# Linear attention with a residual, then a capacity-limited mixture of experts

A Trainium2 kernel in raw Bass, and a series of changes to it. Each change is traced through the code, then its result is given.

The kernel normalizes tokens, projects and combines q, k and v, adds a residual, and writes that residual both to `out` and, after a second normalization, with gate weights to `table`. A digit-by-digit threshold search picks `CAP` tokens per expert, and one-hot matmuls turn the choice into `index`; the asserts and the 20 gathers give `E = 8`, `LAST = 2`, `NC = 3`, and the explicit `up_chunk` calls give `HC = 4`. For each expert, GpSimd gathers rows into `xg`, the tensor engine transposes them and runs `up` and `down`, the scalar engine applies Gelu into a half of `hid`, and the vector engine weighs the result into `y`. GpSimd then scatters `y` into `out` with accumulating DMAs, one expert after another. Explicit semaphores order the engines, among them `gathered`, `xgT_done`, `xgT_ready`, `h_done`, `h_ready`, `y_done`, `y_ready` and `added`.

## The inputs

The reference program's inputs, by name, type and shape:

~~~text
x: float32 [8, 16, 16, 128]
L0_conv_w_qkv: float32 [128, 384]
L0_conv_q_gamma: float32 [16]
L0_conv_q_beta: float32 [16]
L0_conv_k_gamma: float32 [16]
L0_conv_k_beta: float32 [16]
L0_ffn_gate_w: float32 [8, 128]
L0_ffn_gate_b: float32 [8]
L0_ffn_w1: float32 [8, 128, 512]
L0_ffn_b1: float32 [8, 512]
L0_ffn_w2: float32 [8, 512, 128]
L0_ffn_b2: float32 [8, 128]
~~~

## The kernel

This version passes the check below. Parts that the changes do not touch are left out, as marked.

~~~python
from contextlib import ExitStack
import numpy as np
import concourse.bass as bass
from concourse import mybir
F32 = mybir.dt.float32
F16 = mybir.dt.float16
BF16 = mybir.dt.bfloat16
I32 = mybir.dt.int32
U16 = mybir.dt.uint16
U32 = mybir.dt.uint32
ALU = mybir.AluOpType
ACT = mybir.ActivationFunctionType
AX = mybir.AxisListType.X
P = 128
HEADS, DH = 8, 16
TOPK = 2
CAP_FACTOR = 1.2
LN_C_EPS, LN_H_EPS, LN_T_EPS = 1e-6, 1e-5, 1e-5
UPPER_DIGITS = (3, 3, 4, 4)
LOWER_DIGITS = (3, 3, 3, 3, 4)
def build(nc, x, w_qkv, q_gamma, q_beta, k_gamma, k_beta, gate_w, gate_b, w1, b1, w2, b2, out):
    B, L, W, C = x.shape
    N = L * W
    T = B * N
    E, _, HID = w1.shape
    NT = T // P
    TPB = N // P
    HC = HID // P
    CAP = int(CAP_FACTOR * T / E)
    CHUNKS = [(c * P, min(P, CAP - c * P)) for c in range(-(-CAP // P))]
    NC = len(CHUNKS)
    LAST, HALF = NC - 1, P // 2
    assert CHUNKS[LAST][1] <= HALF and E % 2 == 0
    TE = NT * E
    ROW = C + E
    MAJ = 16
    SUB = P // MAJ
    CM = NC * SUB
    ROUNDS = [(half, sum(ds[i + 1:]), d) for half, ds in enumerate((UPPER_DIGITS, LOWER_DIGITS)) for i, d in enumerate(ds)]
    NR = len(ROUNDS)
    CAND = 2 ** max(d for _, _, d in ROUNDS) - 1
    CUTS = (0, 3 * NT // 8, 3 * NT // 4, NT)
    GATHERS_AFTER = (13, 2, 2, 1, 2,)
    X_PARTS = [(0, 1), (1, 2), (2, B // 2), (B // 2, B)]
    def part_of(b):
        return next(n for n, (_, end) in enumerate(X_PARTS) if b < end)
    assert C == P and TE == P and HEADS * DH == C
    x_d = x.rearrange("b l w c -> (b l w) c").rearrange("(t p) c -> p t c", p=P)
    out_rows = out.rearrange("b l w c -> (b l w) c")
    out_d = out_rows.rearrange("(t p) c -> p t c", p=P)
    table = nc.dram_tensor("table", [T, ROW], F32, kind="Internal").ap()
    table_d = table.rearrange("(t p) c -> p t c", p=P)
    with ExitStack() as ctx:
        def sb(name, shape, dt=F32):
            return ctx.enter_context(nc.sbuf_tensor(name, shape, dt))
        def sem(name):
            return ctx.enter_context(nc.semaphore(name))
        x_sb = sb("x_sb", [P, NT, C])
        wqkv = sb("wqkv", [C, 3 * C])
        vecs = sb("vecs", [P, 4, DH])
        gate_rows = sb("gate_rows", [E, C])
        gate_bias = sb("gate_bias", [P, E])
        b1_rows = sb("b1_rows", [E * HC, P])
        b2_sb = sb("b2_sb", [P, E, C])
        w1_sb = sb("w1_sb", [C, E, HID])
        w2_sb = sb("w2_sb", [P, E, HC, C])
        ident = sb("ident", [P, P])
        ones = sb("ones", [P, P])
        head_mask = sb("head_mask", [P, P])
        head_mean = sb("head_mean", [P, P])
        upto = sb("upto", [P, P], BF16)
        warm_rhs = sb("warm_rhs", [P, 512], BF16)
        ones16 = sb("ones16", [P, P], BF16)
        token_id = sb("token_id", [P, NT])
        iota_maj = sb("iota_maj", [P, MAJ])
        iota_cm = sb("iota_cm", [P, CM])
        digits = sb("digits", [P, CAND, E])
        tile_run = sb("tile_run", [P, 2, E, NT])
        expert_run = sb("expert_run", [P, TE])
        spread = sb("spread", [MAJ, SUB, P], F16)
        eps = sb("eps", [P, 2])
        zero1 = sb("zero1", [P, 1])
        col_mean = sb("col_mean", [P, P])
        w_h = sb("w_h", [C, 3 * C])
        w_c = sb("w_c", [C, 3 * C])
        w_sum = sb("w_sum", [C, 2 * HEADS])
        vec_rows = sb("vec_rows", [P, 4, HEADS, DH])
        head_mean_q = sb("head_mean_q", [P, P])
        qbeta_mat = sb("qbeta_mat", [P, P])
        stat = sb("stat", [P, NT, 6])
        mv = sb("mv", [P, NT, 2])
        eps_var = sb("eps_var", [P, NT])
        std = sb("std", [P, NT])
        rstd = sb("rstd", [P, NT])
        xT = sb("xT", [C, T])
        q_work = sb("q_work", [P, 2, T])
        qT, qsqT = q_work[:, 0, :], q_work[:, 1, :]
        kv = sb("kv", [P, NT, 2 * C])
# ... lines 99 to 118 left out
        gateT = sb("gateT", [C, E])
        b1T = sb("b1T", [P, E * HC])
        logit = sb("logit", [P, NT, E])
        shifted = sb("shifted", [P, NT, E])
# ... lines 123 to 157 left out
        grid = sb("grid", [MAJ, E, CM], F16)
        index = sb("index", [P, E, NC + 1], U32)
        PAIR_ROWS = 2 * LAST + 1
        xg = kv[:, :, :].rearrange("p t c -> p (t c)")[:, 0:E // 2 * PAIR_ROWS * ROW].rearrange(
            "p (g n r) -> p g n r", g=E // 2, n=PAIR_ROWS)
        gelu_first = sb("gelu_first", [P, 1])
        xgT = sb("xgT", [C, 2, CAP])
        hid = sb("hid", [P, 2, HC, CAP])
        wb2 = sb("wb2", [P, 2, NC, C])
        y = q_work[:, :, :].rearrange("p a t -> p (a t)")[:, 0:E * NC * C].rearrange(
            "p (e n c) -> p e n c", e=E, n=NC)
        banks = [ctx.enter_context(nc.psum_tensor(f"bank{i}", [P, 512], F32)) for i in range(8)]
        ps_T, ps_q, ps_kv, ps_d, ps_o, ps_T1, ps_qss, misc = banks
# ... lines 171 to 203 left out
        gathered = [sem(f"gathered{e}") for e in range(E)]
        xgT_done, xgT_ready, h_done, h_ready, y_done, y_ready = (
            sem("xgT_done"), sem("xgT_ready"), sem("h_done"), sem("h_ready"), sem("y_done"), sem("y_ready"))
        table_out, out_init = sem("table_out"), sem("out_init")
        added = [sem(f"added{e}") for e in range(E)]
        block = ctx.enter_context(nc.Block())
        def img(b):
            return slice(b * TPB, (b + 1) * TPB)
        def cols(b):
            return slice(b * N, (b + 1) * N)
        def xg_chunk(e, c):
            if c < LAST:
                return xg[:, e // 2, e % 2 * LAST + c, :]
            at = e % 2 * HALF
            return xg[at:at + CHUNKS[LAST][1], e // 2, 2 * LAST, :]
        STEPS = B + 5
        def live(b):
            return 0 <= b < B
        @block.sync
        def _(sp):
            for n, (b0, b1_) in enumerate(X_PARTS):
                part = slice(b0 * TPB, b1_ * TPB)
                sp.dma_start(x_sb[:, part, :], x_d[:, part, :]).then_inc(x_in[n], 16)
                if n == 0:
                    sp.dma_start(wqkv[:, :], w_qkv).then_inc(wqkv_in, 16)
                if n == 1:
                    for k, v in enumerate((q_gamma, q_beta, k_gamma, k_beta)):
                        sp.dma_start(vecs[:, k, :], v.partition_broadcast(P)).then_inc(vecs_in, 16)
                    sp.dma_start(gate_rows[:, :], gate_w).then_inc(gate_in, 16)
            sp.dma_start(gate_bias[:, :], gate_b.partition_broadcast(P)).then_inc(gate_in, 16)
            sp.dma_start(b1_rows[:, :], b1.rearrange("e (c p) -> (e c) p", p=P)).then_inc(b_in, 16)
            sp.dma_start(w1_sb[:, :, :], w1.rearrange("e c h -> c e h")).then_inc(w1_in, 16)
            sp.dma_start(w2_sb[:, :, :, :].rearrange("p e c d -> p (e c) d"),
                         w2.rearrange("e (c p) d -> p (e c) d", p=P)).then_inc(w2_in, 16)
            sp.dma_start(b2_sb[:, :, :].rearrange("p e c -> p (e c)"),
                         b2.rearrange("e c -> (e c)").partition_broadcast(P)).then_inc(b_in, 16)
            for b in range(B):
                sp.wait_ge(x1_ready, b + 1)
                sp.dma_start(out_d[:, img(b), :], x1[:, img(b), :]).then_inc(out_init, 16)
            sp.wait_ge(x2_ready, NT)
            sp.wait_ge(routed_ready, 1)
            sp.dma_start(table_d, rows[:, :, :]).then_inc(table_out, 16)
            sp.wait_ge(out_init, 16 * B)
            sp.wait_ge(table_out, 16)
            for e in range(E):
                sp.wait_ge(added[e], 16 * NC)
        @block.gpsimd
        def _(pool):
            steps = [0]
            def link(ins):
                steps[0] += 1
                ins.then_inc(pool_step, 1)
                pool.wait_ge(pool_step, steps[0])
# ... lines 257 to 271 left out
            def late_constants():
                link(pool.memset(upto[:, :], 0.0))
                pool.affine_select(out=upto[:, :], in_=upto[:, :], compare_op=ALU.is_ge, fill=-1.0,
                                   base=0, pattern=[[1, P]], channel_multiplier=-1)
                pool.memset(ones16[:, :], 1.0)
                pool.memset(tile_run[:, :, :, :], 1.0)
                pool.memset(best[:, :, 0, :], 0.0)
                pool.memset(expert_run[:, :], 1.0)
                pool.iota(digits[:, :, :], [[1, CAND], [0, E]], base=1, channel_multiplier=0, allow_small_or_imprecise_dtypes=True)
                pool.iota(token_id[:, :], [[P, NT]], base=0, channel_multiplier=1, allow_small_or_imprecise_dtypes=True)
                pool.iota(iota_maj[:, :], [[1, MAJ]], base=0, channel_multiplier=0, allow_small_or_imprecise_dtypes=True)
                pool.iota(iota_cm[:, :], [[1, CM]], base=0, channel_multiplier=0, allow_small_or_imprecise_dtypes=True)
                link(pool.memset(spread[:, :, :], 0.0))
                pool.memset(tile_run[:, :, :, 0:1], 0.0)
                pool.memset(expert_run[:, :].rearrange("p (t e) -> p t e", e=E)[:, :, 0:1], 0.0)
                pool.affine_select(out=spread[:, :, :], in_=spread[:, :, :], compare_op=ALU.not_equal, fill=1.0,
                                   base=0, pattern=[[-MAJ, SUB], [1, P]], channel_multiplier=-1).then_inc(const_ready, 1)
            def scale_k(b):
                def by_head(a):
                    return a.rearrange("p t (h d) -> p t h d", d=DH)
                pool.wait_ge(kv_copied, 4 * b + 2)
                pool.wait_ge(kqrstd_ready, b + 1)
                if b == 0:
                    pool.wait_ge(vec_ready, 1)
                link(pool.tensor_tensor(by_head(kn[:, img(b), :]), by_head(kv[:, img(b), 0:C]),
                                        kq_rstd[:, img(b), 0, :].unsqueeze(3).broadcast_to([P, TPB, HEADS, DH]), ALU.mult))
                pool.tensor_tensor(kn[:, img(b), :], kn[:, img(b), :],
                                   vec_rows[:, 2, :, :].rearrange("p h d -> p (h d)").unsqueeze(1).broadcast_to([P, TPB, C]),
                                   ALU.mult).then_inc(kn_ready, 1)
            def residual(b):
                pool.wait_ge(o_used, b + 1)
                pool.tensor_tensor(x1[:, img(b), :], att[:, img(b), :], xb[:, img(b), :], ALU.add).then_inc(x1_ready, 1)
            for s in range(STEPS):
                if live(s - 3):
                    residual(s - 3)
                if live(s - 1):
                    scale_k(s - 1)
            late_constants()
            def gather(e, c):
                pool.wait_ge(index_ready, e + 1)
                if c < LAST:
                    pool.indirect_dma_start(
                        out=xg_chunk(e, c), out_offset=None, in_=table,
                        in_offset=bass.IndirectOffsetOnAxis(ap=index[:, e, c:c + 1], axis=0)).then_inc(gathered[e], 16)
                else:
                    n = HALF + CHUNKS[LAST][1]
                    pool.indirect_dma_start(
                        out=xg[0:n, e // 2, 2 * LAST, :], out_offset=None, in_=table,
                        in_offset=bass.IndirectOffsetOnAxis(ap=index[0:n, e, NC:NC + 1], axis=0)
                    ).then_inc(pair_gathered[e // 2], 16)
            def scatter(e):
                if e == 0:
                    pool.wait_ge(out_init, 16 * B)
                else:
                    pool.wait_ge(added[e - 1], 16 * NC)
                for c, (_, n) in enumerate(CHUNKS):
                    pool.wait_ge(y_ready, NC * e + c + 1)
                    pool.indirect_dma_start(
                        out=out_rows, out_offset=bass.IndirectOffsetOnAxis(ap=index[0:n, e, c:c + 1], axis=0),
                        in_=y[0:n, e, c, :], in_offset=None, compute_op=ALU.add).then_inc(added[e], 16)
            pool.wait_ge(table_out, 16)
            order = []
            for e in range(0, E, 2):
                order += [(e, c) for c in range(LAST)] + [(e + 1, LAST)] + [(e + 1, c) for c in range(LAST)]
            assert sum(GATHERS_AFTER) == len(order)
            done = 0
            for e in range(-1, E):
                if e >= 0:
                    scatter(e)
                n = GATHERS_AFTER[e + 1] if e + 1 < len(GATHERS_AFTER) else 0
                for next_e, c in order[done:done + n]:
                    gather(next_e, c)
                done += n
        @block.scalar
        def _(act):
            def copy_xT(b):
                act.wait_ge(T_done, b + 1)
                act.activation(xT[:, cols(b)], ps_T[:, 0:N], ACT.Copy).then_inc(T_copied, 1)
            def token_std(b):
                act.wait_ge(var_ready, b + 1)
                act.activation(std[:, img(b)], mv[:, img(b), 1], ACT.Sqrt, bias=eps[:, 0:1]).then_inc(std_ready, 1)
            act.wait_ge(const_ready, 1)
            token_std(0)
            copy_xT(0)
            for s in range(STEPS):
                if live(s + 1):
                    copy_xT(s + 1)
                if live(s - 1):
                    act.wait_ge(kqvar_ready, s)
                    act.activation(kq_std[:, img(s - 1), :, :], kq_var[:, img(s - 1), :, :], ACT.Sqrt,
                                   bias=zero1[:, :]).then_inc(kqstd_ready, 1)
                if live(s):
                    act.wait_ge(q_done, s + 1)
                    act.activation(qsqT[:, cols(s)], ps_q[:, 0:N], ACT.Square).then_inc(q_copied, 1)
                    act.activation(qT[:, cols(s)], ps_q[:, 0:N], ACT.Copy).then_inc(q_copied, 1)
                    src = ps_kv[:, :].rearrange("p (t c) -> p t c", t=TPB)
                    act.wait_ge(kv_done, s + 1)
                    act.activation(ksq[:, img(s), :], src[:, :, 0:C], ACT.Square).then_inc(kv_copied, 1)
                    act.activation(kv[:, img(s), 0:C], src[:, :, 0:C], ACT.Copy).then_inc(kv_copied, 1)
                    act.wait_ge(rstd_ready, s + 1)
                    for i in range(TPB):
                        t = s * TPB + i
                        act.activation(kv[:, t, C:2 * C], src[:, i, C:2 * C], ACT.Copy,
                                       scale=rstd[:, t:t + 1]).then_inc(kv_copied, 1)
                if live(s + 1):
                    token_std(s + 1)
                if live(s - 4):
                    act.wait_ge(T1_done, s - 3)
                    act.activation(x1T[:, cols(s - 4)], ps_T1[:, 0:N], ACT.Copy).then_inc(T1_copied, 1)
            act.wait_ge(var2_ready, 1)
            act.activation(std2[:, :], mv2[:, :, 1], ACT.Sqrt, bias=eps[:, 1:2]).then_inc(std2_ready, 1)
            act.wait_ge(shifted_ready, 1)
            act.activation(expd[:, :, :], shifted[:, :, :], ACT.Exp).then_inc(exp_ready, 1)
            act.wait_ge(shift2_ready, 1)
            for t in range(NT):
                act.activation(rows[:, t, 0:C], x1[:, t, :], ACT.Identity, bias=shift2[:, t:t + 1],
                               scale=rstd2[:, t:t + 1]).then_inc(x2_ready, 1)
            def tokens_in(e):
                act.wait_ge(xgT_done, e + 1)
                act.activation(xgT[:, e % 2, :], ps_x[:, 0:CAP], ACT.Copy).then_inc(xgT_ready, 1)
            act.activation(gelu_first[:, :], eps[:, 0:1], ACT.Gelu)
            tokens_in(0)
            for e in range(E):
                if e == 1:
                    tokens_in(1)
                for c in range(HC):
                    act.wait_ge(h_done, HC * e + c + 1)
                    if e >= 2 and c == 0:
                        act.wait_ge(y_done, NC * (e - 1))
                    act.activation(hid[:, e % 2, c, :], ps_h[c][:, 0:CAP], ACT.Gelu,
                                   bias=b1T[:, e * HC + c:e * HC + c + 1]).then_inc(h_ready, 1)
        @block.vector
        def _(dve):
            steps = [0]
            def link(ins):
                steps[0] += 1
                ins.then_inc(dve_step, 1)
                dve.wait_ge(dve_step, steps[0])
            def stats(b):
                dve.wait_ge(x_in[part_of(b)], 16)
                for t in range(b * TPB, (b + 1) * TPB):
                    ins = dve.bn_stats(stat[:, t, :], x_sb[:, t, :])
                link(ins)
                for t in range(b * TPB, (b + 1) * TPB):
                    ins = dve.bn_aggr(mv[:, t, :], stat[:, t, :])
                ins.then_inc(var_ready, 1)
            def stats_rest(b):
                dve.wait_ge(var_ready, b + 1)
                dve.tensor_scalar(eps_var[:, img(b)], mv[:, img(b), 1], LN_C_EPS, LN_H_EPS, ALU.add, ALU.mult)
                dve.wait_ge(std_ready, b + 1)
                dve.reciprocal(rstd[:, img(b)], std[:, img(b)]).then_inc(rstd_ready, 1)
# ... lines 423 to 496 left out
            def per_tile(s):
                return s[:, :].unsqueeze(2).broadcast_to([P, NT, E])
# ... lines 499 to 526 left out
            for r, (half, shift, d) in enumerate(ROUNDS):
# ... lines 528 to 550 left out
                if r == 2:
                    dve.wait_ge(b1T_done, 1)
                    dve.tensor_copy(b1T[:, :], ps_T[:, 0:E * HC])
                dve.wait_ge(summed, r + 1)
                link(dve.scalar_tensor_tensor(best[:, r + half, 1:1 + n, :],
                                              ps_cnt[:, 0:n * E].rearrange("p (n e) -> p n e", e=E), CAP - 0.5,
                                              cand[:, r % 2, 0:n, :], ALU.is_ge, ALU.mult))
                link(dve.tensor_reduce(best[:, r + half + 1, 0, :], best[:, r + half, 0:1 + n, :].rearrange("p n e -> p e n"),
                                       AX, ALU.max))
            link(dve.tensor_copy(thr_lower[:, :], best[:, NR + 1, 0, :]))
            link(dve.tensor_tensor(thr[:, :], thr_lower[:, :], thr_upper[:, :], ALU.bitwise_or))
            weight = g3[:, :, :].rearrange("p t e -> p e t")
            threshold = thr[:, :].bitcast(F32).unsqueeze(2).broadcast_to([P, E, NT])
            dve.tensor_tensor(member[:, 0], weight, threshold, ALU.is_gt)
            link(dve.tensor_tensor(member[:, 1], weight, threshold, ALU.is_equal))
            dve.tensor_tensor_scan(members[:, :, :, :].rearrange("p k e t -> p (k e t)"),
                                   tile_run[:, :, :, :].rearrange("p k e t -> p (k e t)"),
                                   member[:, :, :, :].rearrange("p k e t -> p (k e t)"), 0.0,
                                   ALU.mult, ALU.add).then_inc(member_ready, 1)
            dve.wait_ge(run_done, 1)
            run = ps_run.rearrange("p (k e t) -> p k e t", k=2, e=E)
            places = need[:, :].unsqueeze(2).broadcast_to([P, E, NT])
            link(dve.tensor_scalar(need[:, :], ps_total, -1.0, float(CAP), ALU.mult, ALU.add))
            dve.tensor_tensor(fits[:, :, :], run[:, 1], places, ALU.is_le)
            link(dve.tensor_tensor(capped[:, :, :], run[:, 1], places, ALU.min))
            dve.tensor_tensor(fits[:, :, :], fits[:, :, :], member[:, 1], ALU.mult)
            link(dve.tensor_tensor(pos[:, :, :], capped[:, :, :], run[:, 0], ALU.add))
            link(dve.tensor_tensor(taken[:, :, :], fits[:, :, :], member[:, 0], ALU.add))
            link(dve.tensor_tensor(pos[:, :, :], pos[:, :, :], taken[:, :, :], ALU.mult))
            link(dve.tensor_scalar(slot[:, :], pos[:, :, :].rearrange("p e t -> p (e t)"), 1.0, None, ALU.subtract))
            dve.tensor_scalar(maj[:, :], slot[:, :], MAJ - 1, None, ALU.bitwise_and)
            link(dve.tensor_scalar(cm[:, :], slot[:, :], MAJ.bit_length() - 1, None, ALU.logical_shift_right))
            def col(a, e, n):
                return a[:, e * NT:(e + 1) * NT].unsqueeze(2).broadcast_to([P, NT, n])
            def onehot_cm(e):
                dve.tensor_tensor(oh_cm[:, e], col(cm, e, CM), iota_cm[:, :].unsqueeze(1).broadcast_to([P, NT, CM]),
                                  ALU.is_equal)
            def onehot_maj(e):
                link(dve.tensor_tensor(oh_maj[:, e], col(maj, e, MAJ),
                                       iota_maj[:, :].unsqueeze(1).broadcast_to([P, NT, MAJ]), ALU.is_equal))
            def onehot_tok(e):
                dve.tensor_tensor(oh_tok[:, e], oh_maj[:, e], token_id[:, :].unsqueeze(2).broadcast_to([P, NT, MAJ]),
                                  ALU.mult).then_inc(onehot_ready, 1)
            def copy_grid(e):
                dve.wait_ge(grid_done, e + 1)
                dve.tensor_copy(grid[:, e, :], ps_grid[0:MAJ, 0:CM]).then_inc(grid_ready, 1)
            def copy_index(e):
                dve.wait_ge(index_done, e + 1)
                n = NC + e % 2
                dve.tensor_copy(index[:, e, 0:n], ps_grid[:, 64:64 + n]).then_inc(index_ready, 1)
            def tokens_in(e):
                dve.wait_ge(xgT_done, e + 1)
                if e >= 2:
                    dve.wait_ge(h_done, HC * (e - 1))
                dve.tensor_copy(xgT[:, e % 2, :], ps_x[:, 0:CAP]).then_inc(xgT_ready, 1)
            def weigh_bias(e):
                at, last = e % 2 * HALF, CHUNKS[LAST][1]
                tail = slice(at, at + last)
                mine = slice(e % 2 * LAST, (e % 2 + 1) * LAST)
                dve.wait_ge(xgT_done, e + 1)
                if e >= 2:
                    dve.wait_ge(y_ready, NC * (e - 1))
                dve.tensor_tensor(wb2[:, e % 2, 0:LAST, :], b2_sb[:, e, :].unsqueeze(1).broadcast_to([P, LAST, C]),
                                  xg[:, e // 2, mine, C + e:C + e + 1].broadcast_to([P, LAST, C]), ALU.mult)
                link(dve.tensor_scalar(wb2[tail, e % 2, LAST, :], b2_sb[tail, e, :], xg[tail, e // 2, 2 * LAST, C + e:C + e + 1],
                                       None, ALU.mult))
            def tokens_out(e):
                for c, (_, n) in enumerate(CHUNKS):
                    at = e % 2 * HALF if c == LAST else 0
                    own = slice(at, at + n)
                    dve.wait_ge(y_done, NC * e + c + 1)
                    dve.scalar_tensor_tensor(y[0:n, e, c, :], ps_ys[(NC * e + c) % 2][own, 0:C],
                                             xg_chunk(e, c)[:, C + e:C + e + 1], wb2[own, e % 2, c, :],
                                             ALU.mult, ALU.add).then_inc(y_ready, 1)
            onehot_cm(0)
            onehot_maj(0)
            onehot_tok(0)
            for e in range(E):
                if e + 1 < E:
                    onehot_cm(e + 1)
                    onehot_maj(e + 1)
                copy_grid(e)
                if e + 1 < E:
                    onehot_tok(e + 1)
                copy_index(e)
                if e == E - 3:
                    dve.wait_ge(b_in, 32)
                    weigh_bias(0)
                    tokens_out(0)
                    weigh_bias(1)
            for e in range(1, E):
                if e + 1 < E:
                    tokens_in(e + 1)
                tokens_out(e)
                if e + 1 < E:
                    weigh_bias(e + 1)
        @block.tensor
        def _(pe):
            vr = vec_rows[:, :, :, :].rearrange("p k h d -> p k (h d)")
            def keep_warm(bank, times, width=512):
                for _ in range(times):
                    pe.matmul(bank[:, 0:width], warm_rhs[:, 0:P], warm_rhs[:, 0:width], start=True, stop=True)
            def transpose_x(b):
                pe.wait_ge(x_in[part_of(b)], 16)
                if b == 0:
                    pe.wait_ge(ident_ready, 1)
                else:
                    pe.wait_ge(T_copied, b)
                for i in range(TPB):
                    ins = pe.transpose(ps_T[:, i * P:(i + 1) * P], x_sb[:, b * TPB + i, :], ident[:, :])
                ins.then_inc(T_done, 1)
            def project(b):
                pe.wait_ge(T_copied, b + 1)
                if b == 0:
                    pe.wait_ge(wc_ready, 1)
                else:
                    pe.wait_ge(q_copied, 2 * b)
                pe.matmul(ps_q[:, 0:N], w_c[:, 0:C], xT[:, cols(b)], start=True, stop=True).then_inc(q_done, 1)
                if b >= 1:
                    pe.wait_ge(kv_copied, 4 * b)
                for i in range(TPB):
                    t = b * TPB + i
                    ins = pe.matmul(ps_kv[:, i * 2 * C:(i + 1) * 2 * C], xT[:, t * P:(t + 1) * P],
                                    w_c[:, C:3 * C], start=True, stop=True)
                ins.then_inc(kv_done, 1)
            def sum_q(b):
                pe.wait_ge(q_copied, 2 * b + 1)
                if b == 0:
                    pe.wait_ge(const_ready, 1)
                else:
                    pe.wait_ge(kqvar_ready, b)
                for i in range(TPB):
                    t = b * TPB + i
                    ins = pe.matmul(ps_qss[:, i * HEADS:(i + 1) * HEADS], qsqT[:, t * P:(t + 1) * P],
                                    head_mask[:, ::DH], start=True, stop=True)
                ins.then_inc(qss_done, 1)
            def correlate(b):
                pe.wait_ge(kn_ready, b + 1)
                pe.wait_ge(kv_copied, 4 * (b + 1))
                if b >= 1:
                    pe.wait_ge(dots_ready, b)
                for i in range(TPB):
                    t = b * TPB + i
                    pe.matmul(ps_d[:, 0:P], vr[:, 3, :], kv[:, t, C:2 * C], start=(i == 0), stop=False)
                for i in range(TPB):
                    t = b * TPB + i
                    ins = pe.matmul(ps_d[:, 0:P], kn[:, t, :], kv[:, t, C:2 * C], start=False, stop=(i == TPB - 1))
                ins.then_inc(d_done, 1)
            def attend(b):
                pe.wait_ge(q_copied, 2 * (b + 1))
                pe.wait_ge(dots_ready, b + 1)
                if b >= 1:
                    pe.wait_ge(o_used, b)
                for i in range(TPB):
                    t = b * TPB + i
                    pe.matmul(ps_o[:, i * P:(i + 1) * P], qT[:, t * P:(t + 1) * P], dots_q[:, b, :],
                              start=True, stop=True)
                pe.matmul(ps_o[:, TPB * P:TPB * P + P], qbeta_mat[:, :], dots_b[:, b, :],
                          start=True, stop=True).then_inc(o_done, 1)
            def transpose_x1(b):
                pe.wait_ge(x1_ready, b + 1)
                if b >= 1:
                    pe.wait_ge(T1_copied, b)
                for i in range(TPB):
                    ins = pe.transpose(ps_T1[:, i * P:(i + 1) * P], x1[:, b * TPB + i, :], ident[:, :])
                ins.then_inc(T1_done, 1)
            def gate(b):
                pe.wait_ge(T1_copied, b + 1)
                for i in range(TPB):
                    t = b * TPB + i
                    ins = pe.matmul(ps_logit[:, t * E:(t + 1) * E], x1T[:, t * P:(t + 1) * P], gateT[:, :],
                                    start=True, stop=True)
                ins.then_inc(logit_done, 1)
# ... lines 724 to 751 left out
            pe.wait_ge(b_in, 32)
            pe.transpose(ps_T[:, 0:E * HC], b1_rows[:, :], ident[0:E * HC, 0:E * HC]).then_inc(b1T_done, 1)
            keep_warm(ps_kv, 20)
            pe.wait_ge(const_ready, 2)
            for r, (_, _, d) in enumerate(ROUNDS):
                n = 2 ** d - 1
                for part, (t0, t1) in enumerate(zip(CUTS, CUTS[1:])):
                    pe.wait_ge(compared, (len(CUTS) - 1) * r + part + 1)
                    for t in range(t0, t1):
                        ins = pe.matmul(ps_cnt[:, 0:n * E], ones16[:, :], hits[:, r % 2, 0:n, t, :],
                                        start=(t == 0), stop=(t == NT - 1))
                ins.then_inc(summed, 1)
                keep_warm(ps_kv, 6, 2 * P)
            pe.wait_ge(member_ready, 1)
            pe.matmul(ps_run, upto[:, :], member[:, :, :, :].rearrange("p k e t -> p (k e t)"), start=True, stop=False)
            pe.matmul(ps_run, ones16[:, :], members[:, :, :, :].rearrange("p k e t -> p (k e t)"), start=False, stop=True)
            pe.matmul(ps_total, ones16[:, :], members[:, 0, :, NT - 1], start=True, stop=True).then_inc(run_done, 1)
            keep_warm(ps_kv, 4, 2 * P)
            def find_tokens(e):
                pe.wait_ge(onehot_ready, e + 1)
                if e >= 1:
                    pe.wait_ge(index_ready, e)
                for t in range(NT):
                    ins = pe.matmul(ps_grid[0:MAJ, 0:CM], oh_tok[:, e, t, :], oh_cm[:, e, t, :],
                                    start=(t == 0), stop=(t == NT - 1))
                ins.then_inc(grid_done, 1)
            def spread_tokens(e):
                pe.wait_ge(grid_ready, e + 1)
                by_chunk = grid[:, e, :].rearrange("a (c b) -> a c b", b=SUB)
                for b in range(SUB):
                    ins = pe.matmul(ps_grid[:, 64:64 + NC], spread[:, b, :], by_chunk[:, :, b],
                                    start=(b == 0), stop=(b == SUB - 1))
                half = slice(e % 2 * HALF, (e % 2 + 1) * HALF)
                for b in range(SUB // 2):
                    ins = pe.matmul(ps_grid[half, 64 + NC:64 + NC + 1], spread[:, b, 0:HALF], by_chunk[:, LAST:NC, b],
                                    start=(b == 0), stop=(b == SUB // 2 - 1))
                ins.then_inc(index_done, 1)
            def tokens_in(e):
                pe.wait_ge(gathered[e], 16 * LAST)
                pe.wait_ge(pair_gathered[e // 2], 16)
                if e >= 1:
                    pe.wait_ge(xgT_ready, e)
                for c, (at, n) in enumerate(CHUNKS):
                    rows_at = e % 2 * HALF if c == LAST else 0
                    own = slice(rows_at, rows_at + n)
                    ins = pe.transpose(ps_x[:, at:at + n], xg_chunk(e, c)[:, 0:C], ident[own, own])
                ins.then_inc(xgT_done, 1)
            def up_chunk(e, c):
                if e >= 1:
                    pe.wait_ge(h_ready, HC * (e - 1) + c + 1)
                pe.matmul(ps_h[c][:, 0:CAP], w1_sb[:, e, c * P:(c + 1) * P], xgT[:, e % 2, :],
                          start=True, stop=True).then_inc(h_done, 1)
            def up(e):
                pe.wait_ge(xgT_ready, e + 1)
                for c in range(HC):
                    up_chunk(e, c)
            def down_chunk(e, k):
                if NC * e + k >= 2:
                    pe.wait_ge(y_ready, NC * e + k - 1)
                at, n = CHUNKS[k]
                y_at = e % 2 * HALF if k == LAST else 0
                for c in range(HC):
                    if k == 0:
                        pe.wait_ge(h_ready, HC * e + c + 1)
                    ins = pe.matmul(ps_ys[(NC * e + k) % 2][y_at:y_at + n, 0:C], hid[:, e % 2, c, at:at + n],
                                    w2_sb[:, e, c, :], start=(c == 0), stop=(c == HC - 1))
                ins.then_inc(y_done, 1)
            def down(e):
                for k in range(NC):
                    down_chunk(e, k)
            def look_up(e0, e1):
                for e in range(e0, e1):
                    find_tokens(e)
                    keep_warm(ps_kv, 2)
                    spread_tokens(e)
                    keep_warm(ps_kv, 2)
            early = E // 2
            look_up(0, early)
            tokens_in(0)
            pe.wait_ge(w1_in, 16)
            pe.wait_ge(w2_in, 16)
            pe.wait_ge(xgT_ready, 1)
            up_chunk(0, 0)
            up_chunk(0, 1)
            find_tokens(early)
            up_chunk(0, 2)
            spread_tokens(early)
            up_chunk(0, 3)
            find_tokens(early + 1)
            tokens_in(1)
            spread_tokens(early + 1)
            down(0)
            find_tokens(early + 2)
            pe.wait_ge(xgT_ready, 2)
            up_chunk(1, 0)
            up_chunk(1, 1)
            spread_tokens(early + 2)
            up_chunk(1, 2)
            up_chunk(1, 3)
            tokens_in(2)
            find_tokens(early + 3)
            down_chunk(1, 0)
            spread_tokens(early + 3)
            down_chunk(1, 1)
            down_chunk(1, 2)
            for e in range(2, E):
                up(e)
                if e + 1 < E:
                    tokens_in(e + 1)
                down(e)
_INS = ['x', 'L0_conv_w_qkv', 'L0_conv_q_gamma', 'L0_conv_q_beta', 'L0_conv_k_gamma', 'L0_conv_k_beta',
        'L0_ffn_gate_w', 'L0_ffn_gate_b', 'L0_ffn_w1', 'L0_ffn_b1', 'L0_ffn_w2', 'L0_ffn_b2']
def kernel(**inputs):
    import numpy as _np
    import concourse.bacc as _bacc
    from concourse import mybir as _mybir
    from concourse.bass_utils import run_bass_kernel_spmd as _run
    nc = _bacc.Bacc("TRN2", target_bir_lowering=False, num_devices=1)
    arrays, args = {}, []
    for name in _INS:
        a = _np.ascontiguousarray(inputs[name])
        arrays[f"in_{name}_dram"] = a
        args.append(nc.dram_tensor(f"in_{name}_dram", a.shape, _mybir.dt.from_np(a.dtype), kind="ExternalInput").ap())
    shape = inputs['x'].shape
    out = nc.dram_tensor("out_0_dram", shape, _mybir.dt.float32, kind="ExternalOutput").ap()
    build(nc, *args, out)
    r = _run(nc, [arrays], core_ids=[0])
    return r.results[0]["out_0_dram"]
~~~

## The check

Each version is built for the chip and then run in the instruction-level simulator with its race detector on. The run must end, and the outputs must be finite and agree with the reference within bounds. A version can fail by a data race (a PSUM bank conflict among them), a semaphore race, a deadlock, NaN or inf, wrong values, a read of memory that it has not written, or a refusal by the build. The simulator fills memory that was never written with NaN and refuses most reads of bytes that still belong to an earlier tile.

## Change 1, to the kernel above

~~~diff
--- before.py
+++ after.py
@@ -806,6 +806,8 @@
                 for c in range(HC):
                     up_chunk(e, c)
             def down_chunk(e, k):
+                if k == 0:
+                    pe.wait_ge(h_ready, HC * (e + 1))
                 if NC * e + k >= 2:
                     pe.wait_ge(y_ready, NC * e + k - 1)
                 at, n = CHUNKS[k]
@@ -846,18 +848,16 @@
             up_chunk(1, 0)
             up_chunk(1, 1)
             spread_tokens(early + 2)
+            find_tokens(early + 3)
             up_chunk(1, 2)
             up_chunk(1, 3)
+            spread_tokens(early + 3)
             tokens_in(2)
-            find_tokens(early + 3)
-            down_chunk(1, 0)
-            spread_tokens(early + 3)
-            down_chunk(1, 1)
-            down_chunk(1, 2)
-            for e in range(2, E):
-                up(e)
+            for e in range(1, E):
                 if e + 1 < E:
-                    tokens_in(e + 1)
+                    up(e + 1)
+                if e + 2 < E:
+                    tokens_in(e + 2)
                 down(e)
 _INS = ['x', 'L0_conv_w_qkv', 'L0_conv_q_gamma', 'L0_conv_q_beta', 'L0_conv_k_gamma', 'L0_conv_k_beta',
         'L0_ffn_gate_w', 'L0_ffn_gate_b', 'L0_ffn_w1', 'L0_ffn_b1', 'L0_ffn_w2', 'L0_ffn_b2']
~~~

The change reorders the tensor engine's tail so that `up(e + 1)` and `tokens_in(e + 2)` are issued before `down(e)`, which first waits for `h_ready` to reach `HC * (e + 1)`. Two things are to be checked: whether every wait in `up(e + 1)` and `tokens_in(e + 2)` can be met before `down(e)` runs, and whether each half of `hid` is rewritten only after its `down` has read it.

`up(e + 1)` waits for `xgT_ready` at `e + 2`, posted by the vector engine's `tokens_in(e + 1)`. Ahead of that copy stand `tokens_out(e - 1)` and `weigh_bias(e)`, which need `down(e - 1)` and transposes already issued. `up_chunk(e + 1, c)` waits for `h_ready` at 4e + c + 1, from Gelus of expert e, which need `up(e)` and the `down` calls through e - 2. For `tokens_in(e + 2)`, the last gathers for experts 5, 6 and 7 follow `scatter(0)`, `scatter(2)` and `scatter(3)`. They are needed in trips 3, 4 and 5, after `down(0)`, `down(2)` and `down(3)`. No wait leads to `down(e)`. The earlier `find_tokens(7)` waits for `onehot_ready` at 8 and `index_ready` at 7, which need `spread_tokens(6)` and, through `tokens_out(0)` on the vector queue, `down(0)`; both are issued before it.

The Gelus of expert e write `hid[:, e % 2, c, :]`, last read by `down(e - 2)`. The scalar engine first executes `act.wait_ge(y_done, NC * (e - 1))`. Each expert adds 3, on the last matmul of each chunk, and the Trainium skill's TensorE page says matmuls complete in program order. So `down(e - 2)` has finished reading. `down(e)` itself waits for the Gelus of expert e, whose `up(e)` came a trip earlier or, for e = 1, before the loop, and for `y_ready`, posted from chunks already issued.

Verdict: it passes the check.

Result: the version passed the check.

## Change 2, to the kernel above

~~~diff
--- before.py
+++ after.py
@@ -324,8 +324,8 @@
                     pool.wait_ge(out_init, 16 * B)
                 else:
                     pool.wait_ge(added[e - 1], 16 * NC)
+                pool.wait_ge(y_ready, e + 1)
                 for c, (_, n) in enumerate(CHUNKS):
-                    pool.wait_ge(y_ready, NC * e + c + 1)
                     pool.indirect_dma_start(
                         out=out_rows, out_offset=bass.IndirectOffsetOnAxis(ap=index[0:n, e, c:c + 1], axis=0),
                         in_=y[0:n, e, c, :], in_offset=None, compute_op=ALU.add).then_inc(added[e], 16)
~~~

The change replaces the per-chunk wait on `y_ready` in `scatter(e)` with one wait for `e + 1`, placed before the chunk loop. Two things are to be checked: whether `y_ready` at `e + 1` means that `tokens_out(e)` has written all `NC` chunks of `y` that the scatter reads, and whether the waits on `out_init` and `added[e - 1]` still order the accumulations into `out_rows`.

`tokens_out(e)` writes `NC` = 3 chunks of `y`, and each `scalar_tensor_tensor` ends with `.then_inc(y_ready, 1)`. Expert e is therefore complete at `y_ready` = 3(e + 1), and its chunk c at 3e + c + 1. The new line `pool.wait_ge(y_ready, e + 1)` asks for 1 when e = 0, which the write of chunk 0 alone satisfies.

The loop in `scatter(0)` then issues all three DMAs without another wait. The second reads `y[0:n, 0, 1, :]`, part of `q_work`, while the vector engine's write of that chunk still has only `dve.wait_ge(y_done, NC * e + c + 1)`, here 2, in front of it. The vector engine never waits on `added[0]`, so the write is not ordered after the DMA's read either. The DMA can take bytes that `tokens_out(0)` has not produced. Chunk 2 has the same gap, one DMA later.

The waits `pool.wait_ge(out_init, 16 * B)` and `pool.wait_ge(added[e - 1], 16 * NC)` are unchanged and still order the accumulations after the stores to `out` and between experts. They say nothing about `y`, so the read and the write of chunk 1 race.

Verdict: it fails with a data race.

Result: the version failed with a data race.

~~~text
RaceCondition: Single-core race (core 0)
WRITE(q_work) without proper synchronization with prior op READ(q_work) that updates added0 to 32, but this WRITE only waited on added0 >= 0. The prior op is SDMA packets on SWDGE queue 0 (qPoolDynamic) engines 0,1,2,3,4,5,6,7,8,9,10,11,12,13,14,15 (#14 on engine 0).
Prior Instruction I-251 :  PL DMACopy out=[dt.float32@out_0_dram_set:[[128, 2048], [1, 128]]] in=[dt.float32@q_work_set+128:[[4096, 128], [1, 128]], dt.uint32@index_set+1:[[32, 128], [1, 1]], R[Pool_last_index_249]] queue=qPoolDynamic mode=Copy oob_is_err=True cce_op=AluOpType.add single_packet=False ant_dge_precooked=False  update:S[added0]+=16
[cut]
~~~

## Change 3, on top of change 1

~~~diff
--- before.py
+++ after.py
@@ -40,7 +40,7 @@
     NR = len(ROUNDS)
     CAND = 2 ** max(d for _, _, d in ROUNDS) - 1
     CUTS = (0, 3 * NT // 8, 3 * NT // 4, NT)
-    GATHERS_AFTER = (13, 2, 2, 1, 2,)
+    GATHERS_AFTER = (12, 2, 2, 2, 2,)
     X_PARTS = [(0, 1), (1, 2), (2, B // 2), (B // 2, B)]
     def part_of(b):
         return next(n for n, (_, end) in enumerate(X_PARTS) if b < end)
@@ -608,8 +608,6 @@
                 tail = slice(at, at + last)
                 mine = slice(e % 2 * LAST, (e % 2 + 1) * LAST)
                 dve.wait_ge(xgT_done, e + 1)
-                if e >= 2:
-                    dve.wait_ge(y_ready, NC * (e - 1))
                 dve.tensor_tensor(wb2[:, e % 2, 0:LAST, :], b2_sb[:, e, :].unsqueeze(1).broadcast_to([P, LAST, C]),
                                   xg[:, e // 2, mine, C + e:C + e + 1].broadcast_to([P, LAST, C]), ALU.mult)
                 link(dve.tensor_scalar(wb2[tail, e % 2, LAST, :], b2_sb[tail, e, :], xg[tail, e // 2, 2 * LAST, C + e:C + e + 1],
~~~

The change moves one gather from the initial batch to after `scatter(2)`, shifting those between, and removes the `y_ready` wait from `weigh_bias`. Two things are to be checked: whether each gather is issued after a `scatter` that can finish before the `tokens_in` needing its rows, and whether `tokens_out(e - 2)` has finished reading its half of `wb2` before `weigh_bias(e)` writes it.

`order` holds five gathers per pair of experts, and `(12, 2, 2, 2, 2,)` issues entries 0 to 11 first, then 12 and 13, 14 and 15, 16 and 17, 18 and 19 after `scatter(0)` to `scatter(3)`. Expert 4 waits for entry 12, its pair's shared tail; expert 5 for 14; expert 6 for 17; expert 7 for 19. The tensor engine reaches those `tokens_in` calls in trips 2, 3, 4 and 5, ahead of that trip's `down`. They rest on `scatter(0)`, `scatter(1)`, `scatter(2)` and `scatter(3)`, hence on `down(0)` to `down(3)`, each issued in an earlier trip or before the loop.

On the vector queue `weigh_bias(e)` follows `tokens_out(e - 1)`, whose chunk 1 waits for `y_done` at 3(e - 1) + 2. `down_chunk(e - 1, 1)` posts that value only after `y_ready` has reached 3(e - 1), which counts all three chunks of every expert through e - 2. For `weigh_bias(2)` this means `y_ready` at 3, so `tokens_out(0)` is complete. The reads of that half of `wb2` are thus finished through a semaphore chain that does not use the removed wait.

Verdict: it passes the check.

Result: the version passed the check.

## Change 4, on top of change 1

~~~diff
--- before.py
+++ after.py
@@ -40,7 +40,7 @@
     NR = len(ROUNDS)
     CAND = 2 ** max(d for _, _, d in ROUNDS) - 1
     CUTS = (0, 3 * NT // 8, 3 * NT // 4, NT)
-    GATHERS_AFTER = (13, 2, 2, 1, 2,)
+    GATHERS_AFTER = (13, 1, 1, 2, 2, 1,)
     X_PARTS = [(0, 1), (1, 2), (2, B // 2), (B // 2, B)]
     def part_of(b):
         return next(n for n, (_, end) in enumerate(X_PARTS) if b < end)
@@ -637,13 +637,15 @@
                     dve.wait_ge(b_in, 32)
                     weigh_bias(0)
                     tokens_out(0)
-                    weigh_bias(1)
+            weigh_bias(1)
+            tokens_in(2)
+            weigh_bias(2)
             for e in range(1, E):
-                if e + 1 < E:
-                    tokens_in(e + 1)
+                if e + 2 < E:
+                    tokens_in(e + 2)
                 tokens_out(e)
-                if e + 1 < E:
-                    weigh_bias(e + 1)
+                if e + 2 < E:
+                    weigh_bias(e + 2)
         @block.tensor
         def _(pe):
             vr = vec_rows[:, :, :, :].rearrange("p k h d -> p k (h d)")
@@ -813,8 +815,6 @@
                 at, n = CHUNKS[k]
                 y_at = e % 2 * HALF if k == LAST else 0
                 for c in range(HC):
-                    if k == 0:
-                        pe.wait_ge(h_ready, HC * e + c + 1)
                     ins = pe.matmul(ps_ys[(NC * e + k) % 2][y_at:y_at + n, 0:C], hid[:, e % 2, c, at:at + n],
                                     w2_sb[:, e, c, :], start=(c == 0), stop=(c == HC - 1))
                 ins.then_inc(y_done, 1)
~~~

The change runs the vector engine's `tokens_in` and `weigh_bias` one expert further ahead, respreads `GATHERS_AFTER`, and drops the per-chunk `h_ready` waits in `down_chunk`. Two things are to be checked: whether every gather needed by `tokens_in(e + 2)` follows a `scatter` that does not depend on `tokens_out(e)`, and whether `weigh_bias(e + 2)` writes `wb2` only after `tokens_out(e)` has read that half.

With `(13, 1, 1, 2, 2, 1,)`, entries 0 to 12 of `order` go first, 13 follows `scatter(0)`, 14 `scatter(1)`, 15 and 16 `scatter(2)`, 17 and 18 `scatter(3)`, and 19 `scatter(4)`. Expert 5 needs through entry 14, expert 6 through 17, expert 7 through 19. The vector engine's `tokens_in(e + 2)` takes them at e = 3, 4 and 5, so the scatters required are 1, 3 and 4, below e each time. Their `tokens_out` calls are earlier on its own queue. The tensor engine issues `tokens_in(e + 2)` before `down(e)`, so `xgT_done` also arrives without `tokens_out(e)`.

`weigh_bias(e + 2)` still executes `dve.wait_ge(y_ready, NC * (e - 1))` with its own argument, which is 3(e + 1). Each of experts 0 to e adds 3 as its chunks complete, so `tokens_out(e)` has finished reading that half of `wb2`. For `weigh_bias(2)` the value is 3, all of `tokens_out(0)`.

The dropped waits asked for `h_ready` up to 4e + 4, and `pe.wait_ge(h_ready, HC * (e + 1))` at `k == 0` asks for exactly that.

Verdict: it passes the check.

Result: the version passed the check.

## Change 5, on top of change 4

~~~diff
--- before.py
+++ after.py
@@ -608,8 +608,6 @@
                 tail = slice(at, at + last)
                 mine = slice(e % 2 * LAST, (e % 2 + 1) * LAST)
                 dve.wait_ge(xgT_done, e + 1)
-                if e >= 2:
-                    dve.wait_ge(y_ready, NC * (e - 1))
                 dve.tensor_tensor(wb2[:, e % 2, 0:LAST, :], b2_sb[:, e, :].unsqueeze(1).broadcast_to([P, LAST, C]),
                                   xg[:, e // 2, mine, C + e:C + e + 1].broadcast_to([P, LAST, C]), ALU.mult)
                 link(dve.tensor_scalar(wb2[tail, e % 2, LAST, :], b2_sb[tail, e, :], xg[tail, e // 2, 2 * LAST, C + e:C + e + 1],
~~~

The change removes the wait on `y_ready` that `weigh_bias(e)` made for `e >= 2` before writing `wb2`. Two things are to be checked: whether `tokens_out(e)` is ordered to finish reading its half of `wb2` before `weigh_bias(e + 2)`, issued right after it, writes that half, and whether `weigh_bias(2)`, issued ahead of the loop, is likewise ordered after `tokens_out(0)`.

At e = 1, `tokens_out(1)` issues three instructions reading `wb2[own, 1, c, :]`, and `weigh_bias(3)` follows directly. Its first instruction writes `wb2[:, e % 2, 0:LAST, :]`, chunks 0 and 1 of half 1. Its one remaining wait is `xgT_done` at 4, posted by the tensor engine's `tokens_in(3)`, which is issued before `down(1)`.

The latest ordering comes through chunk 2 of `tokens_out(1)`. It waits for `y_done` at 6, and `down_chunk(1, 2)` posts that after `y_ready` has reached 4: three chunks of expert 0 and chunk 0 of expert 1. The vector engine waits for nothing before this write that covers the completion of chunk 1's read, so the write of `wb2` races with it. Chunk 2's read against the following `tensor_scalar` is equally bare, but that write comes later. It is the detector's rule that is broken: chunk 2's instruction lies between, and the Trainium skill's VectorE page reports that one intervening op removed the stale reads after a write that it measured, so that page gives no reason to expect harm on a chip.

`weigh_bias(2)` is ordered: `weigh_bias(1)`, after `tokens_out(0)` on this strict FIFO queue, ends in a `link`.

Verdict: it fails with a data race.

Result: the version failed with a data race.

~~~text
RaceCondition: Single-core race (core 0)
WRITE(wb2) without proper synchronization with prior op READ(wb2) which is DVE instruction #312, but this WRITE is only synchronized with DVE instructions through #311.
Prior Instruction I-1144 : DVE TensorScalarPtr wait:S[y_done]>=5 out=[dt.float32@q_work_set+512:[[4096, 128], [1, 128]]] in=[dt.float32@bank5_set:[[512, 128], [1, 128]], dt.float32@kv_set+537:[[4096, 128], [1, 1]], dt.float32@wb2_set+512:[[768, 128], [1, 128]]] op0=AluOpType.mult reverse0=False op1=AluOpType.add reverse1=False apply_transpose=False is_tensor_scalar_addr=False is_scalar_tensor_tensor=True is_tensor_tensor_scan=False negate_second_output=False  update:S[y_ready]++1
[cut]
~~~

## Change 6, on top of change 1

~~~diff
--- before.py
+++ after.py
@@ -40,7 +40,7 @@
     NR = len(ROUNDS)
     CAND = 2 ** max(d for _, _, d in ROUNDS) - 1
     CUTS = (0, 3 * NT // 8, 3 * NT // 4, NT)
-    GATHERS_AFTER = (13, 2, 2, 1, 2,)
+    GATHERS_AFTER = (13, 2, 2, 3,)
     X_PARTS = [(0, 1), (1, 2), (2, B // 2), (B // 2, B)]
     def part_of(b):
         return next(n for n, (_, end) in enumerate(X_PARTS) if b < end)
@@ -813,8 +813,6 @@
                 at, n = CHUNKS[k]
                 y_at = e % 2 * HALF if k == LAST else 0
                 for c in range(HC):
-                    if k == 0:
-                        pe.wait_ge(h_ready, HC * e + c + 1)
                     ins = pe.matmul(ps_ys[(NC * e + k) % 2][y_at:y_at + n, 0:C], hid[:, e % 2, c, at:at + n],
                                     w2_sb[:, e, c, :], start=(c == 0), stop=(c == HC - 1))
                 ins.then_inc(y_done, 1)
~~~

The change issues the last three gathers after `scatter(2)` and removes the per-chunk `h_ready` waits inside `down_chunk`. Two things are to be checked: whether the wait for `HC * (e + 1)` at `k == 0` covers every chunk of `hid` that `down(e)` reads, and whether the gathers issued earlier find their `index` entries written and their `xg` rows free.

For expert e the scalar engine posts `h_ready` once per Gelu, four times, bringing it to 4e + 4 when every `hid[:, e % 2, c, :]` is written. `down_chunk(e, 0)` opens with `pe.wait_ge(h_ready, HC * (e + 1))`, the same value, before any matmul of `down(e)`; chunks 1 and 2 follow on the same queue. The removed waits asked for 4e + 1 to 4e + 4 and add nothing to it. The value is reachable, since the Gelus of expert e need `up(e)` and `y_done` at 3(e - 1), both issued before `down(e)`.

`(13, 2, 2, 3,)` moves only entries 18 and 19, the gathers `(7, 0)` and `(7, 1)`, from behind `scatter(3)` to behind `scatter(2)`. Each still executes `pool.wait_ge(index_ready, e + 1)`, here 8, which `copy_index(7)` posts ahead of the vector engine's `tokens_out(1)`. They write `xg[:, 3, 2, :]` and `xg[:, 3, 3, :]`. The 20 gathers fill 4 groups of 5 row slots, one slot each, so no earlier expert's rows lie there. All 20 also remain behind `pool.wait_ge(table_out, 16)`.

Verdict: it passes the check.

Result: the version passed the check.
